# A change to a kernel

A Trainium2 kernel in raw Bass. Each change is traced through the code before it is run; then its result is given, and at the end why.

## The inputs

From the reference program:

~~~python
kernel_name = 'mk_macaron_d1_jaxref_r8_01b902'
~~~

The reference program's inputs, by name, type and shape:

~~~text
L0_attn_x: float32 [1, 1024, 256]
L0_attn_ln1_g: float32 [256]
L0_attn_ln1_b: float32 [256]
L0_attn_ln2_g: float32 [256]
L0_attn_ln2_b: float32 [256]
L0_attn_tm_g: float32 [256]
L0_attn_tm_b: float32 [256]
L0_attn_time_decay: float32 [256]
L0_attn_time_first: float32 [256]
L0_attn_Wk: float32 [256, 256]
L0_attn_Wv: float32 [256, 256]
L0_attn_Wr: float32 [256, 256]
L0_attn_Wo: float32 [256, 256]
L0_attn_bo: float32 [256]
L0_attn_cm_g: float32 [256]
L0_attn_cm_b: float32 [256]
L0_attn_Wck: float32 [256, 1024]
L0_attn_Wcv: float32 [1024, 256]
L0_attn_Wcr: float32 [256, 256]
L0_ffn_norm1_w: float32 [256]
L0_ffn_norm2_w: float32 [256]
L0_ffn_wq: float32 [256, 2048]
L0_ffn_wk: float32 [256, 512]
L0_ffn_wv: float32 [256, 512]
L0_ffn_wo: float32 [2048, 256]
L0_ffn_gate_w: float32 [256, 8]
L0_ffn_w1: float32 [8, 256, 512]
L0_ffn_w3: float32 [8, 256, 512]
L0_ffn_w2: float32 [8, 512, 256]
~~~

## The kernel

This version passes the check below. Parts that the changes do not touch are left out, as marked.

~~~python
from contextlib import ExitStack
import numpy as np
import concourse.bass as bass
from concourse import mybir
F32 = mybir.dt.float32
F32R = mybir.dt.float32r
BF16 = mybir.dt.bfloat16
I32 = mybir.dt.int32
U32 = mybir.dt.uint32
ALU = mybir.AluOpType
ACT = mybir.ActivationFunctionType
AX = mybir.AxisListType
P = 128
T, D = 1024, 256
NT, DC = T // P, D // P
HEADS, KVH, HD = 16, 4, 128
REP = HEADS // KVH
E, F = 8, 512
# ... lines 19 to 21 left out
RI = 1024
IC = RI // P
HALF = 512
SCALE = float(1.0 / np.sqrt(HD))
EPS, EPS_RWKV = 1e-5, 1e-12
# ... lines 27 to 70 left out
        before = [(what, *blocks[n - 1][:2]) for what in ("project", "crossed", "straight", "rotated")] if n else [None] * 4
# ... lines 72 to 90 left out
    for step, before in later:
# ... lines 92 to 97 left out
        for step, (engine, us, at, before) in steps.items():
# ... lines 99 to 123 left out
    found, n, last = {}, 0, [None, None]
# ... lines 125 to 153 left out
    before = (r[:, None] < r[None, :]).astype(np.float32)
# ... lines 155 to 167 left out
def macaron(nc, a, out, scratch):
    xs_dram, ys_dram, xsave_dram = scratch
    with ExitStack() as ctx:
        def sb(name, shape, dt=F32, c=ctx):
            return c.enter_context(nc.sbuf_tensor(name, shape, dt))
        def sem(name):
            return ctx.enter_context(nc.semaphore(name))
        ps = ctx.enter_context(nc.psum_tensor("ps", [P, 8, 512], F32))
        h = sb("h", [P, NT, D])
        rope = sb("rope", [P, 2, T])
        with ExitStack() as phase:
            sb("x_place", [P, NT, D], c=phase)
            xs = sb("xs", [P, 2, D], c=phase)
            ys = sb("ys", [P, 2, D], c=phase)
            xsT = sb("xsT", [P, 2, 2, DC, P], F32R, c=phase)
# ... lines 183 to 194 stand in the diff
        square16 = sb("square16", [P, 3, P], BF16)
        ones16 = sb("ones16", [P, P], BF16)
        ones = sb("ones", [P, P])
# ... lines 198 to 200 left out
        stats = sb("stats", [P, NT, 6])
        meanvar = sb("meanvar", [P, NT, 2])
        mean = sb("mean", [P, NT])
        var = sb("var", [P, 2, NT])
        std = sb("std", [P, 2, NT])
        rstd = sb("rstd", [P, 2, NT])
# ... lines 207 to 209 left out
        with ExitStack() as phase:
# ... lines 211 to 223 left out
        with ExitStack() as phase:
# ... lines 225 to 229 left out
            work = sb("work", [P, NT, E], c=phase)
# ... lines 231 to 243 left out
            with ExitStack() as tiles_phase:
                parts13 = sb("parts13", [P, 2, 2, 2 * DC * F], F32R, c=tiles_phase)
                parts2 = sb("parts2", [P, 2, 2, FC * D], F32R, c=tiles_phase)
            xT = sb("xT", [P, DC, 1 + T], c=phase)
            Wv = sb("Wv", [P, DC, D], c=phase)
            Wr = sb("Wr", [P, DC, D], c=phase)
            Wo = sb("Wo", [P, DC, D], c=phase)
            Wck = sb("Wck", [P, DC, RI], c=phase)
# ... lines 252 to 257 stand in the diff
            decay = sb("decay", [P, HALF], c=phase)
            vsum = sb("vsum", [P, 4], c=phase)
            vmix = sb("vmix", [P, 2], c=phase)
# ... lines 261 to 266 stand in the diff
        leftv = flat[:, NT * D:NT * D + T]
        N1, N2, TMG, TMB, CMG, CMB, TF, TD = range(8)
        S = {}
        for name in (
            "square_in consts_in experts_in x_in cols_in zeros_set zeros_out qkv_in wo_in rwkv_in left_in saved x_back stored "
            "h_ready owner_ready dve_step consts_ready var_ready std_ready y_ready turned xT_ready "
            "w_split wo_split projected_qk projected_v cross_ready straight_ready rotated qk_ready v_high v_low "
            "sines_in qk_sum qk_high "
            "tokT_high tokT_low scores_ready max_ready exp_done rowinv_ready pool_step "
            "turn_done probsT_high probsT_low pv_done attnT_high attnT_low squared out_ps out_added xT_clear "
            "logits_ps routing_ps routed pick_ready scattered gap_ready gap_exp "
# ... lines 278 to 284 stand in the diff
        ys_out = [sem("ys_out_even"), sem("ys_out_odd")]
        gathered = [sem(f"gathered_{t}") for t in range(NT)]
        PAR = [(NS + 1) // 2, NS // 2]
        x_dram = a["L0_attn_x"].rearrange("a (t p) d -> p (a t) d", p=P)
        out_dram = out.rearrange("a (t p) d -> p (a t) d", p=P)
# ... lines 290 to 331 left out
        def _(sp):
            sp.dma_start(x, x_dram).then_inc(S["x_in"], 16)
            sp.dma_start(square[:], a["c_square"].rearrange("p (k n) -> p k n", k=3)).then_inc(S["square_in"], 16)
            def load_constants():
                for n, name in enumerate(("L0_ffn_norm1_w", "L0_ffn_norm2_w", "L0_attn_tm_g", "L0_attn_tm_b",
                                          "L0_attn_cm_g", "L0_attn_cm_b", "L0_attn_time_first", "L0_attn_time_decay")):
                    with nc.allow_non_contiguous_dma(reason="256 single features"):
                        sp.dma_start(cols[:, :, n], column(name)).then_inc(S["cols_in"], 16)
                sp.dma_start(rope[:], a["c_rope"].rearrange("p (k t) -> p k t", k=2)).then_inc(S["consts_in"], 16)
                sp.dma_start(small[:], a["c_small"]).then_inc(S["consts_in"], 16)
                sp.dma_start(gate[:], chunks("L0_ffn_gate_w")).then_inc(S["consts_in"], 16)
            def load_expert(e):
                sp.dma_start(w1[:, e], a["L0_ffn_w1"][e].rearrange("(c p) n -> p c n", p=P)).then_inc(S["experts_in"], 16)
                sp.dma_start(w3[:, e], a["L0_ffn_w3"][e].rearrange("(c p) n -> p c n", p=P)).then_inc(S["experts_in"], 16)
                sp.dma_start(w2[:, e], a["L0_ffn_w2"][e].rearrange("(c p) n -> p c n", p=P)).then_inc(S["experts_in"], 16)
            def attention_weights(f):
                def load(g, first=False):
                    gg = f * KVH + g
                    sp.dma_start(w_in[:, :, 0:REP * HD], wq_d[:, :, bass.ds(g, 1), :]).then_inc(S["qkv_in"], 16)
                    sp.dma_start(w_in[:, :, REP * HD:REP * HD + HD], wk_d[:, :, bass.ds(g, 1), :]).then_inc(S["qkv_in"], 16)
                    sp.dma_start(w_in[:, :, REP * HD + HD:], wv_d[:, :, bass.ds(g, 1), :]).then_inc(S["qkv_in"], 16)
                    if first:
                        load_constants()
                    sp.dma_start(wo_in[:], wo_d[:, bass.ds(g, 1), :, :]).then_inc(S["wo_in"], 16)
# ... lines 356 to 359 left out
                with sp.Fori(1, KVH) as g:
                    sp.wait_ge(S["w_split"], 2 * (f * KVH + g))
                    sp.wait_ge(S["wo_split"], 2 * (f * KVH + g))
                    load(g)
            def load_xs(k, par):
                sp.dma_start(xs[:, par, :], xs_tiles[:, bass.ds(2 * k + par, 1), :]).then_inc(xs_in[par], 16)
            def store_ys(f, k, par):
                sp.wait_ge(S["ys_ready"], NS * f + 2 * k + par + 1)
                sp.dma_start(ys_tiles[:, bass.ds(2 * k + par, 1), :], ys[:, par, :]).then_inc(ys_out[par], 16)
            def moe(f):
                sp.wait_ge(S["out_ps"], 2 * NT * KVH * (f + 1))
                sp.wait_ge(S["squared"], NT * (f + 1))
                for e in range(RES, E):
                    load_expert(e)
                sp.wait_ge(S["scattered"], 16 * 16 * (f + 1))
                for par in range(2):
                    load_xs(0, par)
                sp.dma_start(x, x_dram if f == 0 else xsave).then_inc(S["x_back"], 16)
                sp.wait_ge(S["xs_turned"], NS * f + 1)
                load_xs(1, 0)
                with sp.Fori(0, (NS - 3) // 2) as k:
                    sp.wait_ge(S["xs_turned"], NS * f + 2 * k + 2)
                    load_xs(k + 1, 1)
                    store_ys(f, k, 0)
                    sp.wait_ge(S["xs_turned"], NS * f + 2 * k + 3)
                    load_xs(k + 2, 0)
                    store_ys(f, k, 1)
                k = (NS - 3) // 2
                store_ys(f, k, 0)
# ... lines 389 to 397 stand in the diff
            attention_weights(0)
            moe(0)
            sp.wait_ge(S["turned"], 3 * NT)
            sp.dma_start(leftv, a["c_left"]).then_inc(S["left_in"], 16)
            sp.wait_ge(S["x_final"], 1)
            sp.dma_start(xsave, x).then_inc(S["saved"], 16)
# ... lines 404 to 412 stand in the diff
        def _(pool):
            pool.memset(back, 0.0).then_inc(S["zeros_set"], 1)
            pool.wait_ge(S["zeros_set"], 1)
# ... lines 416 to 421 left out
            def split(g_n, dst, src, arrived, need, signal):
                pool.wait_ge(S[arrived], need * (g_n + 1))
                one = ones[:, 0:1].rearrange("p (a b) -> p a b", a=1).broadcast_to([P, src.shape[1], src.shape[2]])
                pool.tensor_tensor(dst[:, 0], src, one, ALU.mult).then_inc(S[signal], 1)
                pool.wait_ge(S[signal], 2 * g_n + 1)
                pool.tensor_tensor(dst[:, 1], src, dst[:, 0].bitcast(F32), ALU.subtract).then_inc(S[signal], 1)
            def group(f, g, order):
                grp = Group(f, g, order)
                for what, i, k in order["Pool"]:
# ... lines 431 to 436 left out
                    _, half, dst = qk_place(i, k)
# ... lines 438 to 455 left out
                    pool.tensor_tensor(dst[:, 0], direct, across, ALU.add).then_inc(S["rotated"], 1)
# ... lines 457 to 459 left out
                    pool.tensor_tensor(dst[:, 1], direct, dst[:, 0].bitcast(F32), ALU.subtract).then_inc(S["qk_ready"], 1)
# ... lines 461 to 463 left out
            def attention(f):
                pool.wait_ge(S["w_split"], 2 * KVH * f + 1)
                pool.tensor_tensor(w_qkv[:, 1], w_in[:], w_qkv[:, 0].bitcast(F32), ALU.subtract).then_inc(S["w_split"], 1)
# ... lines 467 to 471 left out
            def split_w2(f, tau, par):
                e = pool.value_load(owner[0:1, bass.ds(tau, 1)], min_val=0, max_val=E - 1)
                pool.wait_ge(S["w2_high"], NS * f + tau + 1)
                pool.tensor_tensor(parts2[:, par, 1], experts[:, bass.ds(e, 1), 2 * DC * F:], parts2[:, par, 0].bitcast(F32),
                                   ALU.subtract).then_inc(S["w2_low"], 1)
            def moe(f):
# ... lines 478 to 492 left out
                for t in range(NT):
                    for k in range(TOPK):
                        pool.indirect_dma_start(
# ... lines 496 to 503 stand in the diff
        def _(act):
            n_std = [0]
            def sqrt(k=1):
# ... lines 507 to 509 left out
            def group(f, g, order):
                grp = Group(f, g, order)
                gg = grp.gg
                for what, i, k in order["ACT"]:
                    if what == "crossed":
                        n, (_, across), s = grp.qk_n((i, k)), grp.terms((i, k)), grp.slot(("project", i, k))
                        scale = SCALE if i == "k" else 1.0
# ... lines 517 to 521 left out
                        act.activation(across[0:64, :], ps[64:128, 2 * s, :], ACT.Copy, scale=scale)
                        act.activation(across[64:128, :], ps[0:64, 2 * s, :], ACT.Copy, scale=scale
                                       ).then_inc(S["cross_ready"], 1)
                    if what == "qk_high":
                        (direct, _), (_, _, dst) = grp.terms((i, k)), qk_place(i, k)
                        act.wait_ge(S["qk_sum"], len(_first) * f + grp.qk[i, k] + 1)
                        act.activation(dst[:, 0], direct, ACT.Copy).then_inc(S["qk_high"], 1)
                    if what == "v_high":
# ... lines 530 to 533 left out
                        act.activation(values[:, 0, 4 * i:4 * i + 4, :], ps[:, 2 * s, :].rearrange("p (t n) -> p t n", t=4),
                                       ACT.Copy).then_inc(S["v_high"], 1)
                    if what == "exp":
# ... lines 537 to 541 left out
                        act.activation(probs[:, i % 2, k, 0:w],
                                       ps[:, 2 * slot_n:2 * slot_n + 2, :].rearrange("p b n -> p (b n)")[:, 0:w], ACT.Exp,
                                       bias=negmax[:, m:m + 1], accum_out=rowsum[:, r:r + 1]).then_inc(S["exp_done"], 1)
                    if what == "high":
                        m = turns_before(i) + k
                        act.wait_ge(S["turn_done"], TURNS * gg + m + 1)
                        act.activation(probsT[:, m % 3, 0, :], ps[:, 4 + m % 2, :], ACT.Copy).then_inc(S["probsT_high"], 1)
                    if what == "attn_high":
                        act.wait_ge(S["pv_done"], NT * gg + i + 1)
                        act.activation(attnT[:, i % 2, 0, :], ps[:, 6 + i % 2, :], ACT.Copy).then_inc(S["attnT_high"], 1)
            def attention(f):
                act.wait_ge(S["qkv_in"], 48 * (KVH * f + 1))
                act.activation(w_qkv[:, 0], w_in[:], ACT.Copy).then_inc(S["w_split"], 1)
                for t in range(NT):
                    act.wait_ge(S["h_ready"], NT * f + t + 1)
                    act.activation(y[:, t, :], h[:, t, :], ACT.Copy, scale=rstd[:, 1, t:t + 1]).then_inc(S["y_ready"], 1)
# ... lines 558 to 579 left out
            def split_w2(f, tau, par):
# ... lines 581 to 583 left out
                act.activation(parts2[:, par, 0], experts[:, bass.ds(e, 1), 2 * DC * F:], ACT.Copy).then_inc(S["w2_high"], 1)
            def take_xs(f, tau, par):
                act.wait_ge(S["xs_turned"], NS * f + tau + 1)
                for c in range(DC):
                    last = act.activation(xsT[:, par, 0, c, :], ps[:, 4 + par, c * P:(c + 1) * P], ACT.Copy,
                                          scale=cols[:, c, N2:N2 + 1])
# ... lines 590 to 593 left out
            def take_hid(f, tau, par):
                act.wait_ge(S["hid_turned"], NS * f + tau + 1)
                act.activation(hidT[:, par, 0], ps[:, 6, :], ACT.Copy).then_inc(S["hidT_high"], 1)
            def moe(f):
# ... lines 598 to 617 left out
                step(2, 0)
                with act.Fori(1, (NS - 3) // 2) as k:
                    step(2 * k + 1, 1)
# ... lines 621 to 648 stand in the diff
                        if n >= 2:
                            act.wait_ge(S["cv_used"], n - 1)
                        act.activation(rg[:, n % 2, 0:D], ps[:, 4 + n % 2, D:2 * D], ACT.Sigmoid).then_inc(S["cv_sig"], 1)
# ... lines 652 to 654 left out
            rwkv()
# ... lines 656 to 659 left out
        def _(dve):
            steps = [0]
            def link(ins):
                steps[0] += 1
                ins.then_inc(S["dve_step"], 1)
                dve.wait_ge(S["dve_step"], steps[0])
            n_std = [0]
            n_turn = [0]
            def rstds(k=1):
# ... lines 669 to 678 stand in the diff
            def normalise(dst, src, row=0, signal=False):
                for t in range(NT):
                    last = dve.tensor_scalar(dst[:, t, :], src[:, t, :], meanvar[:, t, 0:1], rstd[:, row, t:t + 1],
                                             ALU.subtract, ALU.mult)
                    if signal:
                        last.then_inc(S["y_ready"], 1)
                if not signal:
                    link(last)
            def scale_rows(dst, src, row, signal):
                for t in range(NT):
                    last = dve.tensor_scalar(dst[:, t, :], src[:, t, :], rstd[:, row, t:t + 1], None, ALU.mult)
                    if signal:
                        last.then_inc(S["y_ready"], 1)
                if not signal:
                    link(last)
            def two_norms(eps1, eps2):
                link(dve.tensor_scalar(var[:, 0, :], meanvar[:, :, 1], eps1, None, ALU.add))
                link(dve.reciprocal(std[:, 0, :], var[:, 0, :]))
                link(dve.tensor_tensor(var[:, 1, :], meanvar[:, :, 1], std[:, 0, :], ALU.mult))
                dve.tensor_scalar(var[:, 1, :], var[:, 1, :], eps2, None, ALU.add).then_inc(S["var_ready"], 1)
                rstds(2)
            def one_norm(eps):
                dve.tensor_scalar(var[:, 0, :], meanvar[:, :, 1], eps, None, ALU.add).then_inc(S["var_ready"], 1)
                rstds()
            def take_turned(gain, bias=None):
                u0 = NT * n_turn[0]
                n_turn[0] += 1
                for t in range(NT):
                    dve.wait_ge(S["turned"], u0 + t + 1)
                    src = ps[:, 4 + t % 4, 0:D].rearrange("p (c n) -> p c n", c=DC)
                    for c in range(DC):
                        dst = xT[:, c, 1 + t * P:1 + (t + 1) * P]
                        g = cols[:, c, gain:gain + 1]
                        if bias is None:
                            last = dve.tensor_scalar(dst, src[:, c, :], g, None, ALU.mult)
                        else:
                            last = dve.tensor_scalar(dst, src[:, c, :], g, cols[:, c, bias:bias + 1], ALU.mult, ALU.add)
                    last.then_inc(S["xT_ready"], 1)
            dve.memset(ones[:], 1.0)
            dve.memset(ones16[:], 1.0)
            dve.wait_ge(S["square_in"], 16)
# ... lines 720 to 726 stand in the diff
                                      ALU.subtract, ALU.mult).then_inc(S["h_ready"], 1)
                if f == 0:
                    dve.wait_ge(S["cols_in"], 16 * 8)
                    dve.wait_ge(S["consts_in"], 16 * 3)
                u0 = NT * n_turn[0]
                n_turn[0] += 1
                for t in range(NT):
                    dve.wait_ge(S["tokT_high"], NT * f + t + 1)
                    for c in range(DC):
                        place = slice(t * P, (t + 1) * P)
                        last = dve.scalar_tensor_tensor(
                            out=tokT[:, 1, c, place], in0=ps[:, 4 + t % 4, c * P:(c + 1) * P], scalar=cols[:, c, N1:N1 + 1],
                            in1=tokT[:, 0, c, place].bitcast(F32), op0=ALU.mult, op1=ALU.subtract)
                    last.then_inc(S["xT_ready"], 1)
# ... lines 741 to 745 left out
            def group(f, g, order):
                grp = Group(f, g, order)
                gg = grp.gg
                for what, i, k in order["DVE"]:
                    if what == "straight":
# ... lines 751 to 755 left out
                        dve.scalar_tensor_tensor(out=direct, in0=ps[:, 2 * s, :],
                                                 scalar=SCALE if i == "k" else 1.0,
                                                 in1=rope[:, 0, half * HALF:(half + 1) * HALF],
                                                 op0=ALU.mult, op1=ALU.mult).then_inc(S["straight_ready"], 1)
# ... lines 760 to 770 left out
                    if what == "v_low":
# ... lines 772 to 774 left out
                        dve.tensor_tensor(part[:, 1], ps[:, 2 * s, :].rearrange("p (t n) -> p t n", t=4),
                                          part[:, 0].bitcast(F32), ALU.subtract).then_inc(S["v_low"], 1)
# ... lines 777 to 781 left out
                    if what == "low":
                        m = turns_before(i) + k
                        dve.wait_ge(S["probsT_high"], TURNS * gg + m + 1)
                        dve.tensor_tensor(probsT[:, m % 3, 1, :], ps[:, 4 + m % 2, :], probsT[:, m % 3, 0, :].bitcast(F32),
                                          ALU.subtract).then_inc(S["probsT_low"], 1)
                    if what == "attn_low":
                        m = (i % 4) * REP
                        dve.wait_ge(S["attnT_high"], NT * gg + i + 1)
                        dve.tensor_tensor(attnT[:, i % 2, 1, :], ps[:, 6 + i % 2, :], attnT[:, i % 2, 0, :].bitcast(F32),
                                          ALU.subtract).then_inc(S["attnT_low"], 1)
                        dve.reciprocal(rowinv[:, m:m + REP], rowsum[:, m:m + REP]).then_inc(S["rowinv_ready"], 1)
                    if what == "added":
# ... lines 794 to 796 left out
                        for hd in (2 * k, 2 * k + 1):
                            if hd:
                                dve.wait_ge(S["out_added"], REP * (NT * gg + i) + hd)
                            dve.scalar_tensor_tensor(out=h[:, i, :], in0=ps[:, 6 + i % 2, (hd % 2) * D:(hd % 2 + 1) * D],
                                                     scalar=rowinv[:, m + hd:m + hd + 1], in1=h[:, i, :],
                                                     op0=ALU.mult, op1=ALU.add).then_inc(S["out_added"], 1)
# ... lines 803 to 807 left out
            def route(f):
# ... lines 809 to 812 left out
                for k in range(TOPK):
                    src = logits if k == 0 else work
# ... lines 815 to 851 left out
            def split_up(f, tau, par, e):
                for k in range(2):
                    block = slice(k * DC * F, (k + 1) * DC * F)
                    dve.wait_ge(S["w13_high"], 2 * (NS * f + tau) + k + 1)
                    dve.tensor_tensor(parts13[:, par, 1, block], experts[:, bass.ds(e, 1), block],
                                      parts13[:, par, 0, block].bitcast(F32), ALU.subtract).then_inc(S["w13_low"], 1)
# ... lines 858 to 864 left out
            def gate_hid(f, tau, par):
                dve.wait_ge(S["silu_done"], NS * f + tau + 1)
                dve.tensor_tensor(hid[:, par, :], gated[:, par, :], ps[:, 2 * par + 1, :], ALU.mult).then_inc(S["hid_ready"], 1)
# ... lines 868 to 876 left out
            def moe(f):
# ... lines 878 to 908 left out
                if f == 0:
                    dve.memset(xT[:, :, 0:1], 0.0)
                dve.wait_ge(S["x_back"], 16 * (f + 1))
                for t in range(NT):
                    dve.wait_ge(gathered[t], 32 * (f + 1))
                    for k in range(TOPK):
                        link(dve.scalar_tensor_tensor(out=h[:, t, :], in0=back[:, k, t, :], scalar=wts[:, k, t:t + 1],
# ... lines 916 to 939 stand in the diff
                    link(dve.tensor_scalar(mixT[:, c, :], xT[:, c, 0:T], vmix[:, c:c + 1], None, ALU.mult))
# ... lines 941 to 950 stand in the diff
                for c in range(DC):
                    dve.tensor_scalar(vwide[:, c, :], ones[:], vmix[:, c:c + 1], None, ALU.mult).then_inc(S["vw_ready"], 1)
                dve.wait_ge(S["u_done"], 1)
                link(dve.tensor_tensor(u[:], ps[:, 0, 0:D], rows[:, 4, :], ALU.add))
                wide = u[:].rearrange("p (o d) -> p o d", o=1).broadcast_to([P, 2, D])
                for n in range(NT // 2):
# ... lines 957 to 985 stand in the diff
            rwkv()
            attention(1)
            moe(1)
        @block.tensor
        def _(pe):
            n_turn = [0]
            pe.wait_ge(S["consts_ready"], 1)
            def turn_token(t):
                u0 = NT * n_turn[0]
                pe.wait_ge(S["y_ready"], u0 + t + 1)
                if t >= 4:
                    pe.wait_ge(S["xT_ready"], u0 + t - 3)
# ... lines 998 to 1000 left out
            def turn_tokens():
                for t in range(NT):
                    turn_token(t)
                n_turn[0] += 1
            def tokens(c, t):
                return xT[:, c, 1 + t * P:1 + (t + 1) * P]
            def attention(f):
                turn_tokens()
                pe.wait_ge(S["xT_ready"], NT * n_turn[0])
# ... lines 1010 to 1012 left out
                group(f, KVH - 1, ORDERS[False])
            def products(dst, lhsT, rhs, start, stop):
                pe.matmul(dst, lhsT[0], rhs[0], start=start, stop=False)
# ... lines 1016 to 1021 stand in the diff
                gg = grp.gg
                every = slice(None)
                for step in order["PE"]:
                    what, i, k = step
# ... lines 1026 to 1036 left out
                    if what == "project" and i == "v":
                        if k == 0:
                            pe.wait_ge(S["w_split"], 2 * (gg + (2 if order is not FIRST else 1)))
                        for t in range(4 * k, 4 * k + 4):
                            dst = ps[:, 2 * s, (t % 4) * HD:(t % 4 + 1) * HD]
# ... lines 1042 to 1129 left out
            def moe(f):
                def gate_logits(t):
                    pe.wait_ge(S["xT_ready"], NT * n_turn[0] + t + 1)
# ... lines 1133 to 1166 left out
                step(NS - 2, 1, k + 1)
                step(NS - 1, 0, k + 1, more=False)
                turn_hid(f, NS - 1, 0)
# ... lines 1170 to 1178 stand in the diff
                    last.then_inc(S["v_done"], 1)
                pe.wait_ge(S["mix_ready"], 2)
                for n in range(NT // 2):
                    if n >= 2:
                        pe.wait_ge(S["r_ready"], n - 1)
                    for k in range(2):
                        t = 2 * n + k
                        for c in range(DC):
                            last = pe.matmul(ps[:, 4 + n % 2, k * D:(k + 1) * D], mixT[:, c, t * P:(t + 1) * P], Wr[:, c, :],
                                             start=(c == 0), stop=(c == DC - 1))
                    last.then_inc(S["r_done"], 1)
                    if n == 1:
                        pe.wait_ge(S["vw_ready"], 2)
                        for c in range(DC):
# ... lines 1193 to 1218 stand in the diff
            rwkv()
            attention(1)
            moe(1)
# ... lines 1222 to 1237 left out
    out = nc.dram_tensor("out_dram", (1, T, D), F32, kind="ExternalOutput").ap()
# ... lines 1239 to 1244 left out
~~~

## The check

Each version is built for the chip and then run in the instruction-level simulator with its race detector on. The run must end, and the outputs must be finite and agree with the reference within bounds. A version can fail by a data race, a semaphore race, a deadlock, NaN or inf, wrong values, a read of memory that it has not written, or a refusal by the build. The simulator fills memory that was never written with NaN and refuses most reads of bytes that still belong to an earlier tile.

## Change 1, to the kernel above

~~~diff
--- before.py
+++ after.py
@@ -183,12 +183,15 @@
             gated = sb("gated", [P, 2, F], c=phase)
             hid = sb("hid", [P, 2, F], c=phase)
             hidT = sb("hidT", [P, 2, 2, F], F32R, c=phase)
+        with ExitStack() as phase:
+            sb("x_place_too", [P, NT, D], c=phase)
+            kT_low0 = sb("kT_low0", [P, IC // 2, HALF], F32R, c=phase)
+            kT_high = sb("kT_high", [P, IC, HALF], F32R, c=phase)
         probs = sb("probs", [P, 2, REP, T])
         flat = probs[:].rearrange("p a b t -> p (a b t)")
         x = flat[:, 0:NT * D].rearrange("p (t d) -> p t d", t=NT)
         y = flat[:, NT * D:2 * NT * D].rearrange("p (t d) -> p t d", t=NT)
         back = flat[:, 2 * NT * D:].rearrange("p (k t d) -> p k t d", k=2, t=NT)
-        kT = flat[:, 2 * NT * D:].rearrange("p (i t) -> p i t", i=IC)
         zeros = flat[:, 2 * NT * D:].rearrange("p (n d) -> p n d", d=D)
         square = sb("square", [P, 3, P])
         ident = square[:, 0, :]
@@ -252,6 +255,7 @@
             Wcv = sb("Wcv", [P, IC, D], c=phase)
             Wcr = sb("Wcr", [P, DC, D], c=phase)
             rows = sb("rows", [P, 5, D], c=phase)
+            kT_low1 = sb("kT_low1", [P, IC // 2, HALF], F32R, c=phase)
         with ExitStack() as phase:
             sb("resident_too", [P, RES, 3 * DC * F], c=phase)
             mixT = sb("mixT", [P, DC, T], c=phase)
@@ -261,6 +265,11 @@
             vwide = sb("vwide", [P, DC, P], c=phase)
             u = sb("u", [P, D], c=phase)
             rg = sb("rg", [P, 2, HALF], c=phase)
+            ck_parts = sb("ck_parts", [P, 2, DC, RI], F32R, c=phase)
+            cv_parts = sb("cv_parts", [P, 2, IC, D], F32R, c=phase)
+            cr_parts = sb("cr_parts", [P, 2, DC, D], F32R, c=phase)
+            xT_parts = sb("xT_parts", [P, 2, DC, 1 + T], F32R, c=phase)
+        relu = mixT[:].rearrange("p c (k n) -> p (c k) n", k=2)
         crossed4 = flat[:, 0:NT * D].rearrange("p (k n) -> p k n", k=4)
         straight4 = flat[:, NT * D:2 * NT * D].rearrange("p (k n) -> p k n", k=4)
         left = y
@@ -278,7 +287,8 @@
             "xs_turned xsT_high xsT_ready up_done silu_done hid_ready hid_turned hidT_high hidT_ready down_done ys_ready "
             "w13_high w13_low w2_high w2_low "
             "mix_ready v_done decay_done decay_used vw_ready u_done u_ready r_done r_ready r_used ck_done ck_relu ck_sq "
-            "cv_done cv_sig cv_used x_final"
+            "rows_in shift_ready gained scaled biased kT_high kT_ready ck_split ck_split_low xT_high xT_low "
+            "cv_done cv_sig cv_used x_final out_ready"
         ).split():
             S[name] = sem(name)
         xs_in = [sem("xs_in_even"), sem("xs_in_odd")]
@@ -389,9 +399,10 @@
                 store_ys(f, k, 1)
                 store_ys(f, k + 1, 0)
                 if f == 0:
+                    sp.wait_ge(gathered[NT - 1], 32)
                     for n, name in enumerate(("ln1_g", "ln1_b", "ln2_g", "ln2_b", "bo")):
                         sp.dma_start(rows[:, n, :], a["L0_attn_" + name].rearrange("(a d) -> a d", a=1)
-                                     .broadcast_to([P, D])).then_inc(S["rwkv_in"], 16)
+                                     .broadcast_to([P, D])).then_inc(S["rows_in"], 16)
                     for tile, src in ((Wv, "L0_attn_Wv"), (Wr, "L0_attn_Wr"), (Wo, "L0_attn_Wo"),
                                       (Wck, "L0_attn_Wck"), (Wcv, "L0_attn_Wcv"), (Wcr, "L0_attn_Wcr")):
                         sp.dma_start(tile[:], chunks(src)).then_inc(S["rwkv_in"], 16)
@@ -404,9 +415,10 @@
             attention_weights(1)
             sp.wait_ge(S["saved"], 16)
             moe(1)
-            sp.wait_ge(S["x_final"], 2)
-            sp.dma_start(out_dram, x).then_inc(S["stored"], 16)
-            sp.wait_ge(S["stored"], 16)
+            for t in range(NT):
+                sp.wait_ge(S["out_ready"], t + 1)
+                sp.dma_start(out_dram[:, t, :], x[:, t, :]).then_inc(S["stored"], 16)
+            sp.wait_ge(S["stored"], 16 * NT)
             for par in range(2):
                 sp.wait_ge(ys_out[par], 16 * 2 * PAR[par])
         @block.gpsimd
@@ -496,8 +508,29 @@
                             out=back[:, k, t, :], out_offset=None, in_=ys_dram,
                             in_offset=bass.IndirectOffsetOnAxis(ap=slot[:, k, t:t + 1], axis=0)
                         ).then_inc(gathered[t], 16)
+            def add_bias(k):
+                for t in range(NT):
+                    pool.wait_ge(S["scaled"], NT * (k // 2) + t + 1)
+                    pool.tensor_tensor(y[:, t, :], y[:, t, :], rows[:, k, :], ALU.add).then_inc(S["biased"], 1)
+            def rwkv():
+                pool.wait_ge(S["rows_in"], 16 * 5)
+                add_bias(1)
+                for n, (parts, weights) in enumerate(((ck_parts, Wck), (cv_parts, Wcv), (cr_parts, Wcr))):
+                    pool.wait_ge(S["ck_split"], n + 1)
+                    pool.tensor_tensor(parts[:, 1], weights[:], parts[:, 0].bitcast(F32), ALU.subtract
+                                       ).then_inc(S["ck_split_low"], 1)
+                add_bias(3)
+                pool.wait_ge(S["xT_high"], 1)
+                pool.tensor_tensor(xT_parts[:, 1, :, 0:1], xT[:, :, 0:1], xT_parts[:, 0, :, 0:1].bitcast(F32), ALU.subtract
+                                   ).then_inc(S["xT_low"], 1)
+                for t in range(NT):
+                    place = slice(1 + t * P, 1 + (t + 1) * P)
+                    pool.wait_ge(S["xT_high"], t + 2)
+                    pool.tensor_tensor(xT_parts[:, 1, :, place], xT[:, :, place], xT_parts[:, 0, :, place].bitcast(F32),
+                                       ALU.subtract).then_inc(S["xT_low"], 1)
             attention(0)
             moe(0)
+            rwkv()
             attention(1)
             moe(1)
         @block.scalar
@@ -621,28 +654,56 @@
                     step(2 * k + 2, 0)
                 step(NS - 2, 1, 1)
                 step(NS - 1, 0, 0)
+            def second_norm(n):
+                act.wait_ge(S["shift_ready"], n + 1)
+                for t in range(NT):
+                    act.activation(y[:, t, :], y[:, t, :], ACT.Identity, scale=rstd[:, 0, t:t + 1], bias=mean[:, t:t + 1]
+                                   ).then_inc(S["y_ready"], 1)
             def rwkv():
                 sqrt(2)
                 sqrt()
+                second_norm(0)
+                act.wait_ge(S["rwkv_in"], 16 * 6)
                 act.wait_ge(S["left_in"], 16)
                 for n in range(4):
-                    hc, th = divmod(n, 2)
+                    th, hc = divmod(n, 2)
                     if n:
                         act.wait_ge(S["decay_used"], n)
                     act.activation(decay[:], leftv[:, th * HALF:(th + 1) * HALF], ACT.Exp,
                                    scale=cols[:, hc, TD:TD + 1]).then_inc(S["decay_done"], 1)
+                    if n < 3:
+                        parts, weights = ((ck_parts, Wck), (cv_parts, Wcv), (cr_parts, Wcr))[n]
+                        act.activation(parts[:, 0], weights[:], ACT.Copy).then_inc(S["ck_split"], 1)
                 for n in range(NT // 2):
                     act.wait_ge(S["r_done"], n + 1)
                     if n >= 2:
                         act.wait_ge(S["r_used"], n - 1)
                     act.activation(rg[:, n % 2, :], ps[:, 4 + n % 2, :], ACT.Sigmoid).then_inc(S["r_ready"], 1)
                 sqrt()
+                for t in range(NT):
+                    act.wait_ge(S["gained"], t + 1)
+                    act.activation(y[:, t, :], y[:, t, :], ACT.Copy, scale=rstd[:, 0, t:t + 1]).then_inc(S["scaled"], 1)
                 sqrt()
+                second_norm(1)
+                act.activation(xT_parts[:, 0, :, 0:1], xT[:, :, 0:1], ACT.Copy).then_inc(S["xT_high"], 1)
+                for t in range(NT):
+                    place = slice(1 + t * P, 1 + (t + 1) * P)
+                    act.wait_ge(S["xT_ready"], 4 * NT + t + 1)
+                    act.activation(xT_parts[:, 0, :, place], xT[:, :, place], ACT.Copy).then_inc(S["xT_high"], 1)
                 for th in range(2):
-                    for ic in range(IC):
+                    for ic in range(IC + 1):
                         n = th * IC + ic
-                        act.wait_ge(S["ck_done"], n + 1)
-                        act.activation(kT[:, ic, :], ps[:, n % 4, :], ACT.Relu).then_inc(S["ck_relu"], 1)
+                        if ic < IC:
+                            act.wait_ge(S["ck_done"], n + 1)
+                            if n >= 4:
+                                act.wait_ge(S["kT_ready"], n - 3)
+                            act.activation(relu[:, n % 4, :], ps[:, n % 4, :], ACT.Relu).then_inc(S["ck_relu"], 1)
+                        if ic:
+                            n -= 1
+                            act.wait_ge(S["ck_sq"], n + 1)
+                            if th:
+                                act.wait_ge(S["cv_done"], 4)
+                            act.activation(kT_high[:, ic - 1, :], relu[:, n % 4, :], ACT.Copy).then_inc(S["kT_high"], 1)
                     for t in range(4):
                         n = th * 4 + t
                         act.wait_ge(S["cv_done"], n + 1)
@@ -669,10 +730,7 @@
                 n_std[0] += 1
                 dve.wait_ge(S["std_ready"], n_std[0])
                 link(dve.reciprocal(rstd[:, 0:k, :], std[:, 0:k, :]))
-            def moments(src):
-                for t in range(NT):
-                    last = dve.bn_stats(stats[:, t, :], src[:, t, :])
-                link(last)
+            def aggregate():
                 for t in range(NT):
                     last = dve.bn_aggr(meanvar[:, t, :], stats[:, t, :])
                 link(last)
@@ -720,7 +778,11 @@
             dve.tensor_copy(square16[:], square[:]).then_inc(S["consts_ready"], 1)
             dve.wait_ge(S["x_in"], 16)
             def attention(f):
-                moments(x)
+                if f == 0:
+                    for t in range(NT):
+                        last = dve.bn_stats(stats[:, t, :], x[:, t, :])
+                    link(last)
+                aggregate()
                 two_norms(EPS, EPS)
                 for t in range(NT):
                     dve.tensor_scalar(h[:, t, :], x[:, t, :], meanvar[:, t, 0:1], rstd[:, 0, t:t + 1],
@@ -916,24 +978,36 @@
                                                       in1=h[:, t, :], op0=ALU.mult, op1=ALU.add))
                     last = dve.scalar_tensor_tensor(out=x[:, t, :], in0=h[:, t, :], scalar=0.5, in1=x[:, t, :],
                                                     op0=ALU.mult, op1=ALU.add)
+                    if f == 0:
+                        link(last)
+                        last = dve.bn_stats(stats[:, t, :], x[:, t, :])
+                    else:
+                        last.then_inc(S["out_ready"], 1)
                 if f == 0:
                     link(last)
-                else:
-                    last.then_inc(S["x_final"], 1)
-            def gain_rows(dst, k):
-                for j, op in ((0, ALU.mult), (1, ALU.add)):
-                    row = rows[:, k + j, :].rearrange("p (o d) -> p o d", o=1).broadcast_to([P, NT, D])
-                    link(dve.tensor_tensor(dst, dst, row, op))
+            def shift():
+                dve.scalar_tensor_tensor(out=mean[:], in0=meanvar[:, :, 0], scalar=-1.0, in1=rstd[:, 0, :],
+                                         op0=ALU.mult, op1=ALU.mult).then_inc(S["shift_ready"], 1)
+            def biased_moments(n, work):
+                for t in range(NT + 2):
+                    if t < NT:
+                        work(t)
+                    if t >= 2:
+                        dve.wait_ge(S["biased"], NT * n + t - 1)
+                        last = dve.bn_stats(stats[:, t - 2, :], y[:, t - 2, :])
+                link(last)
+                aggregate()
+                one_norm(EPS_RWKV)
+                shift()
             def rwkv():
-                dve.wait_ge(S["rwkv_in"], 16 * 11)
-                moments(x)
+                aggregate()
                 two_norms(EPS, EPS_RWKV)
                 normalise(h, x)
-                scale_rows(y, h, 1, False)
-                gain_rows(y, 0)
-                moments(y)
-                one_norm(EPS_RWKV)
-                normalise(y, y, signal=True)
+                dve.wait_ge(S["rows_in"], 16 * 5)
+                def first_gain(t):
+                    dve.scalar_tensor_tensor(out=y[:, t, :], in0=h[:, t, :], scalar=rstd[:, 1, t:t + 1], in1=rows[:, 0, :],
+                                             op0=ALU.mult, op1=ALU.mult).then_inc(S["scaled"], 1)
+                biased_moments(0, first_gain)
                 take_turned(TMG, TMB)
                 link(dve.tensor_scalar(vmix[:], cols[:, :, TF], -1.0, 1.0, ALU.mult, ALU.add))
                 for c in range(DC):
@@ -941,10 +1015,12 @@
                     dve.scalar_tensor_tensor(out=mixT[:, c, :], in0=xT[:, c, 1:1 + T], scalar=cols[:, c, TF:TF + 1],
                                              in1=mixT[:, c, :], op0=ALU.mult, op1=ALU.add).then_inc(S["mix_ready"], 1)
                 for n in range(4):
+                    th, hc = divmod(n, 2)
                     dve.wait_ge(S["v_done"], n + 1)
                     dve.wait_ge(S["decay_done"], n + 1)
                     dve.tensor_tensor_reduce(out=decay[:], in0=ps[:, n, :], in1=decay[:], scale=1.0, scalar=0.0,
-                                             op0=ALU.mult, op1=ALU.add, accum_out=vsum[:, n:n + 1]).then_inc(S["decay_used"], 1)
+                                             op0=ALU.mult, op1=ALU.add, accum_out=vsum[:, 2 * hc + th:2 * hc + th + 1]
+                                             ).then_inc(S["decay_used"], 1)
                 dve.wait_ge(S["decay_used"], 4)
                 dve.wait_ge(S["mix_ready"], 2)
                 link(dve.tensor_reduce(vmix[:], vsum[:].rearrange("p (c k) -> p c k", c=2), AX.X, ALU.add))
@@ -957,29 +1033,40 @@
                     dve.wait_ge(S["r_ready"], n + 1)
                     r2 = rg[:, n % 2, :].rearrange("p (k d) -> p k d", k=2)
                     link(dve.tensor_tensor(r2, r2, wide, ALU.mult))
-                    last = dve.tensor_tensor(h[:, 2 * n:2 * n + 2, :], h[:, 2 * n:2 * n + 2, :], r2, ALU.add)
-                    last.then_inc(S["r_used"], 1)
-                dve.wait_ge(S["r_used"], NT // 2)
-                moments(h)
+                    dve.tensor_tensor(h[:, 2 * n:2 * n + 2, :], h[:, 2 * n:2 * n + 2, :], r2, ALU.add).then_inc(S["r_used"], 1)
+                    dve.wait_ge(S["r_used"], n + 1)
+                    for t in (2 * n, 2 * n + 1):
+                        last = dve.bn_stats(stats[:, t, :], h[:, t, :])
+                link(last)
+                aggregate()
                 one_norm(EPS_RWKV)
-                normalise(y, h)
-                gain_rows(y, 2)
-                moments(y)
-                one_norm(EPS_RWKV)
-                normalise(y, y, signal=True)
+                def second_gain(t):
+                    dve.scalar_tensor_tensor(out=y[:, t, :], in0=h[:, t, :], scalar=meanvar[:, t, 0:1], in1=rows[:, 2, :],
+                                             op0=ALU.subtract, op1=ALU.mult).then_inc(S["gained"], 1)
+                biased_moments(1, second_gain)
                 take_turned(CMG, CMB)
                 for th in range(2):
-                    for ic in range(IC):
+                    for ic in range(IC + 1):
                         n = th * IC + ic
-                        dve.wait_ge(S["ck_relu"], n + 1)
-                        dve.tensor_tensor(kT[:, ic, :], kT[:, ic, :], kT[:, ic, :], ALU.mult).then_inc(S["ck_sq"], 1)
+                        if ic < IC:
+                            dve.wait_ge(S["ck_relu"], n + 1)
+                            dve.tensor_tensor(relu[:, n % 4, :], relu[:, n % 4, :], relu[:, n % 4, :], ALU.mult
+                                              ).then_inc(S["ck_sq"], 1)
+                        if ic:
+                            n -= 1
+                            low = (kT_low0, kT_low1)[(ic - 1) // 4][:, (ic - 1) % 4, :]
+                            dve.wait_ge(S["kT_high"], n + 1)
+                            dve.tensor_tensor(low, relu[:, n % 4, :], kT_high[:, ic - 1, :].bitcast(F32), ALU.subtract
+                                              ).then_inc(S["kT_ready"], 1)
                     for t in range(4):
                         n = th * 4 + t
                         dve.wait_ge(S["cv_sig"], n + 1)
                         link(dve.tensor_tensor(rg[:, n % 2, D:2 * D], rg[:, n % 2, 0:D], ps[:, 4 + n % 2, 0:D], ALU.mult))
                         link(dve.tensor_tensor(h[:, n, :], h[:, n, :], rg[:, n % 2, D:2 * D], ALU.add))
                         dve.tensor_tensor(x[:, n, :], x[:, n, :], h[:, n, :], ALU.add).then_inc(S["cv_used"], 1)
-                dve.wait_ge(S["cv_used"], NT)
+                        dve.wait_ge(S["cv_used"], n + 1)
+                        last = dve.bn_stats(stats[:, n, :], x[:, n, :])
+                link(last)
                 dve.sem_inc(S["x_final"], 1)
             attention(0)
             moe(0)
@@ -1016,6 +1103,7 @@
                 pe.matmul(dst, lhsT[1], rhs[0], start=False, stop=False)
                 return pe.matmul(dst, lhsT[0], rhs[1], start=False, stop=stop)
             def parts(tensor, *index):
+                index += (slice(None),) * (len(tensor.shape) - 2 - len(index))
                 return [tensor[(slice(None), part) + index] for part in range(2)]
             def group(f, g, order):
                 grp = Group(f, g, order)
@@ -1170,9 +1258,11 @@
                 down(f, NS - 1, 0)
             def rwkv():
                 turn_tokens()
-                pe.wait_ge(S["xT_ready"], NT * n_turn[0])
+                pe.wait_ge(S["rwkv_in"], 16 * 6)
                 for n in range(4):
-                    hc, th = divmod(n, 2)
+                    th, hc = divmod(n, 2)
+                    if hc == 0:
+                        pe.wait_ge(S["xT_ready"], NT * n_turn[0] - 4 * (1 - th))
                     for c in range(DC):
                         last = pe.matmul(ps[:, n, :], Wv[:, c, hc * P:(hc + 1) * P], xT[:, c, 1 + th * HALF:1 + (th + 1) * HALF],
                                          start=(c == 0), stop=(c == DC - 1))
@@ -1193,26 +1283,32 @@
                             last = pe.matmul(ps[:, 0, 0:D], vwide[:, c, :], Wo[:, c, :], start=(c == 0), stop=(c == DC - 1))
                         last.then_inc(S["u_done"], 1)
                 turn_tokens()
-                pe.wait_ge(S["xT_ready"], NT * n_turn[0])
+                def receptance(n):
+                    for c in range(DC):
+                        products(ps[:, 4 + n % 2, D:2 * D], parts(xT_parts, c, slice(1 + n * P, 1 + (n + 1) * P)),
+                                 parts(cr_parts, c), c == 0, c == DC - 1)
+                pe.wait_ge(S["ck_split_low"], 3)
                 for th in range(2):
+                    pe.wait_ge(S["xT_low"], 1 + 4 * (th + 1))
                     for ic in range(IC):
                         n = th * IC + ic
                         if n >= 4:
                             pe.wait_ge(S["ck_relu"], n - 3)
                         for c in range(DC):
-                            last = pe.matmul(ps[:, n % 4, :], Wck[:, c, ic * P:(ic + 1) * P], xT[:, c, th * HALF:(th + 1) * HALF],
-                                             start=(c == 0), stop=(c == DC - 1))
+                            last = products(ps[:, n % 4, :], parts(ck_parts, c, slice(ic * P, (ic + 1) * P)),
+                                            parts(xT_parts, c, slice(th * HALF, (th + 1) * HALF)), c == 0, c == DC - 1)
                         last.then_inc(S["ck_done"], 1)
-                    pe.wait_ge(S["ck_sq"], IC * (th + 1))
                     for t in range(4):
                         n = th * 4 + t
                         if n >= 2:
                             pe.wait_ge(S["cv_used"], n - 1)
-                        for c in range(DC):
-                            pe.matmul(ps[:, 4 + n % 2, D:2 * D], tokens(c, n), Wcr[:, c, :], start=(c == 0), stop=(c == DC - 1))
+                        receptance(n)
+                        if t == 0:
+                            pe.wait_ge(S["kT_ready"], IC * (th + 1))
                         for ic in range(IC):
-                            last = pe.matmul(ps[:, 4 + n % 2, 0:D], kT[:, ic, t * P:(t + 1) * P], Wcv[:, ic, :],
-                                             start=(ic == 0), stop=(ic == IC - 1))
+                            place = slice(t * P, (t + 1) * P)
+                            last = products(ps[:, 4 + n % 2, 0:D], [kT_high[:, ic, place], (kT_low0, kT_low1)[ic // 4][:, ic % 4, place]],
+                                            parts(cv_parts, ic), ic == 0, ic == IC - 1)
                         last.then_inc(S["cv_done"], 1)
             attention(0)
             moe(0)
~~~

### Trace

1. Hunks in diff order.
   - Allocations: `kT` loses its view of `flat`. `kT_low0` and `kT_high` go on a new overlay phase, `kT_low1` after `rows`. `ck_parts`, `cv_parts`, `cr_parts`, `xT_parts` follow `rg`, and `relu` is a view of `mixT`.
   - Semaphores: `rows_in shift_ready gained scaled biased kT_high kT_ready ck_split ck_split_low xT_high xT_low out_ready`.
   - SP: `rows` loads wait for `gathered[NT - 1]` and count on `rows_in`. The output goes out per token on `out_ready`.
   - Pool: `rwkv()` with `add_bias`, weight low parts and `xT_parts` low.
   - ACT: `second_norm`, weight and `xT` high parts, row scaling, `relu` ring, `kT_high`.
   - DVE: `aggregate`, `shift`, `biased_moments`, `vsum` index swap, square and low parts, early `bn_stats`.
   - PE: `parts` padding, early start of the Wv products, three-term products for ck, cv, cr.

2. Views. `mixT` is [P,2,1024], so `relu` is [P,4,512], four slots of 2 KiB per partition. Its first write is ACT's Relu after `act.wait_ge(S["ck_done"], n + 1)`. PE reaches the first ck product after its last `mixT` product, and MATMULs complete in program order, so the old reads are finished. Closed.

3. `parts`: `index += (slice(None),) * (len(tensor.shape) - 2 - len(index))`. `xT_parts` has 4 dims and 2 indices, so 0 are added; `cr_parts` with 1 index gains 1. The operands are [P,128] and [P,256] or [P,512], at most one 2 KiB bank out. Legal.

4. Pool's operands are all SBUF (`y`, `rows`, weights, `xT`), so the rule that GpSimd cannot touch PSUM is met. Each low part follows its high part through `ck_split` or `xT_high`.

5. First bias pass. DVE's `first_gain(t)` raises `scaled` to t+1 and Pool's add waits for t+1. DVE's `bn_stats` of token t-2 waits for `biased` t-1. At t=2 DVE needs 1, and Pool needs only `scaled` 1. At t=9 DVE needs 8. No cycle. `second_norm(0)` waits for `shift_ready` 1, raised after all eight biases, so `y` is ordered for ACT. The second pass runs `gained` (DVE), `scaled` 9..16 (ACT), `biased` 9..16 (Pool). ACT does this scaling before `second_norm(1)`. Closed.

6. `vsum`: bank n holds th = n//2, hc = n%2, and the result goes to column 2*hc+th; the reduction groups c=2, k=2. The decay read on ACT uses the same divmod. PE's first half waits for `NT * n_turn[0] - 4`, tokens 0..3. Consistent.

7. `relu` ring by hand. n=0: Relu to slot 0, `ck_relu` 1, DVE square, `ck_sq` 1. At ic=1 ACT does slot 1, then `kT_high` 1, and DVE writes low, `kT_ready` 1. n=4 waits for `kT_ready` 1, so slot 0 is free. ic=8 does only n=7. In the second half ACT's `kT_high` write waits for `cv_done` 4, and DVE's low write waits for that `kT_high`. PE's reads of the first half are thus done. Taken alone, the ring has no cycle.

8. Question: does PE's receptance product in bank 4 meet DVE's read of token 4 in that bank, now that PE no longer waits for the whole turn? PE's ck product n=4 waits for `ck_relu` 1, and ACT reaches that Relu only after its eight `xT_ready` waits. If those waits name the whole second turn, the bank is free. That makes the count in those waits decisive.

9. The ACT line is `act.wait_ge(S["xT_ready"], 4 * NT + t + 1)`: values 33 (t=0), 37 (t=4), 40 (t=7). What is `xT_ready` after the second turn of the rwkv block? DVE increments it once per token: eight in `attention(0)`, where `n_turn[0] += 1` is shown, and eight in each `take_turned`. PE's `turn_token` uses the same base `u0 = NT * n_turn[0]` for `y_ready` and `xT_ready`, and DVE uses the same base for `turned`, so the three counts advance together, eight per turn.

10. The turn in `moe(0)` is partly left out, so the number must come from other lines. SP has `sp.wait_ge(S["turned"], 3 * NT)` before loading `leftv`, which covers the bytes of `y` tokens 0..3. ACT needs `left_in` for the decay, between the two rwkv turns. If the first rwkv turn ended at 4*NT, SP's wait would pass before that turn and the load would land on `y` while `y` is in use. If it ended at 2*NT, SP would wait for the second turn, which needs the decay. The version that passes therefore has the first rwkv turn as turn three: attention 1, moe 2, rwkv 3. The second is turn four and raises `xT_ready` from 24 to 32.

11. Could hidden `xT_ready` increments in `moe(0)` supply another eight? The removed line `pe.wait_ge(S["xT_ready"], NT * n_turn[0])` was PE's only guard for reading tokens 4..7 of `xT` after the first rwkv turn. Eight extra increments would have let it pass before `xT` was written. So the count equals 8 times the turns: 25..32 during the second rwkv turn. ACT's wait for 33 names turn five, in `attention(1)`.

12. Follow the block.
    - ACT finishes `second_norm(1)` and the column-0 copy (`xT_high` 1), then waits for `xT_ready` 33.
    - DVE finishes `take_turned(CMG, CMB)` at 32 and enters the channel mix at `dve.wait_ge(S["ck_relu"], 1)`; ACT has issued no Relu.
    - Pool does `xT_low` 1 and stops at `pool.wait_ge(S["xT_high"], 2)`.
    - PE finishes the turn and stops at `pe.wait_ge(S["xT_low"], 5)`.
    - SP waits for `x_final` 1, which DVE raises later.

    The only engine that increments `xT_ready` is DVE, and DVE is behind ACT. All five engines wait for ever.

13. Remaining places. The output loop waits for `out_ready` t+1 and stores 8 times, with `stored` at 128: consistent. The `bn_stats` in `moe(0)` and in the cv loop follow a `link` or a `cv_used` wait on their source. Overlay sizes cannot be totalled, since the neighbouring allocations are left out. No earlier fault shows in the printed lines.

14. Weighing: the wait for `4 * NT + t + 1` in ACT's rwkv is one turn too high and is met on every schedule, before any output is stored. The conclusion rests on the shared turn base and on SP's `3 * NT`, with the moe turn itself unseen. The forecast is a hang in the channel mix of the rwkv block, with ACT at 33 against a count of 32.

Verdict before the run: it deadlocks (chance of passing: 6 in 100).

### Result

The version deadlocked.

~~~text
DeadlockException: Deadlock detected!
simulate(): machine quiescent with 76 timeline(s) still parked — deadlock:
  core 0 I-198: parked on SemWait { wait: SyncWait { sync_type: semaphore, id: 202, ant_name: Some("x_final"), wait_mode: sem_ge_imm, wait_value: Some(1), wait_reg: None }, receive_overhead_ns: 0 }
  core 0 I-2466: parked on SemWait { wait: SyncWait { sync_type: semaphore, id: 122, ant_name: Some("xT_ready"), wait_mode: sem_ge_imm, wait_value: Some(33), wait_reg: None }, receive_overhead_ns: 8 }
  core 0 I-5268: parked on SemWait { wait: SyncWait { sync_type: semaphore, id: 186, ant_name: Some("ck_relu"), wait_mode: sem_ge_imm, wait_value: Some(1), wait_reg: None }, receive_overhead_ns: 7 }
[cut]
~~~

## Trying a fix

Steps 9 to 12 found it: the parked `xT_ready` wait for 33 is ACT's first of eight, against a count of 32. `ck_relu` 1 is DVE's wait and `x_final` 1 is SP's, both behind it; the message is cut there. The base must be `3 * NT`.

~~~diff
--- before.py
+++ after.py
@@ -689,5 +689,5 @@
                 for t in range(NT):
                     place = slice(1 + t * P, 1 + (t + 1) * P)
-                    act.wait_ge(S["xT_ready"], 4 * NT + t + 1)
+                    act.wait_ge(S["xT_ready"], 3 * NT + t + 1)
                     act.activation(xT_parts[:, 0, :, place], xT[:, :, place], ACT.Copy).then_inc(S["xT_high"], 1)
                 for th in range(2):
~~~

ACT now waits for 25 to 32, which `take_turned(CMG, CMB)` supplies token by token, so each copy follows its own token and Relu still follows the whole turn. That also keeps bank 4 free for the receptance product. The space is unchanged and the build already passed. The remaining risk is a race or wrong values in the channel mix, on the overlaid tiles or in the second half, which never ran before. Chance of passing: 88 in 100.

The patched version passed the check.

The pass confirms the base: with targets 25 to 32, the patched version ends with the right values and no race, in the simulator and not on a chip. The patch cures the fault, since each copy now waits for its own token. It gives up no part of the change. The races and wrong values that the forecast left open did not appear.

## Why change 1 failed

The rule comes from the code: a wait is met only if the count can reach its target without work that lies behind the waiting engine. Before the change ACT had no `xT_ready` wait here. PE took its target from `n_turn[0]`, and ACT followed through `ck_done`. The Trainium skill's page on debugging hangs lists unsatisfiable semaphore waits as a cause of hangs, so a chip should hang too (not run).

The trace in hindsight. Steps 9 to 12 decided it, and they hold. The turn in `moe(0)` is left out; step 10 inferred it from `sp.wait_ge(S["turned"], 3 * NT)` and step 11 from the removed PE wait. The pass of the patched version, with `3 * NT + t + 1`, bears out that placement. It also settles the condition in step 8: ACT's last wait covers the whole second turn before the first Relu. The sizes that step 13 could not total are settled only so far as the build and that pass show.

To carry over. When a change adds a wait on a semaphore that counts through the whole kernel, count the increments made before that point and check that the target belongs to the intended turn. Where a turn is left out, waits on a counter that advances with it can fix the number.
